# Four-layer graph neural network with edge messages, normalisation and node update

A Trainium2 kernel in raw Bass, and a series of changes to it. Each change is traced through the code, then its result is given.

The kernel scatters 50000 edges into record tables ordered by destination and by source, and runs four message layers over 55 groups of eight tiles each. In a layer, Pool gathers node rows by indirect DMA, TensorE forms products and column sums in PSUM, ScalarE builds the factors and copies PSUM to SBUF, and VectorE multiplies, reduces and keeps the running sums. In layer 2 a root term is computed beside the messages: rows of `h` are transposed, passed through ScalarE into `rootT`, multiplied by `Wroot` into `psR`, and added to `x` by VectorE. A final node update over seven chunks uses all the engines and ends with a residual sum. Everything is ordered by explicit semaphores, most of which count one step per group, per tile or per chunk.

## The inputs

The reference program's inputs, by name, type and shape:

~~~text
x: float32 [100000, 16]
src: int32 [50000]
dst: int32 [50000]
edge_attr_2: float32 [50000, 2]
edge_attr_8: float32 [50000, 8]
edge_weight: float32 [50000]
node_vec1: float32 [100000, 1]
L0_gnn_weight: float32 [16]
L0_gnn_self_loop_weight: float32 []
L1_gnn_weight: float32 [4, 4, 16, 16]
L2_gnn_ln_g_n: float32 [16]
L2_gnn_ln_b_n: float32 [16]
L2_gnn_We_n: float32 [8, 128]
L2_gnn_be_n: float32 [128]
L2_gnn_Wr_n: float32 [16, 8]
L2_gnn_b_n: float32 [8]
L2_gnn_ln_g_r: float32 [16]
L2_gnn_ln_b_r: float32 [16]
L2_gnn_We_r: float32 [8, 128]
L2_gnn_be_r: float32 [128]
L2_gnn_Wr_r: float32 [16, 8]
L2_gnn_b_r: float32 [8]
L3_gnn_W_msg_tp: float32 [16, 8, 16]
L3_gnn_W_msg_lin: float32 [16, 16]
L3_gnn_W_upd_tp: float32 [16, 16, 16]
L3_gnn_W_upd_lin: float32 [16, 16]
~~~

## The kernel

This version passes the check below. Parts that the changes do not touch are left out, as marked.

~~~python
import concourse.bass as bass
from concourse import mybir
from contextlib import ExitStack
P = 128
N, E, D = 100000, 50000, 16
COLS = 784
NPAD = P * COLS
BC = 16
NB = COLS // BC
BW = BC * D
ROWS = 3
JB = 17
NBS = ROWS * JB
JW = JB * 28
CH = 112
NCH = COLS // CH
CW = CH * D
PER = CH // BC
FULL = N // COLS
LAST = N - FULL * COLS
WIDE = FULL // 16 * 16
ET = E // P
REST = E - ET * P
EC = 392
VS, GS = 14, 28
NAT = ET + 1
T = 440
G = 8
GROUPS = T // G
RING = 4
FD, FS = 21, 13
D_EW, D_SRC, D_LO, D_HI, D_REV, D_FWD = 0, 1, 2, 3, 4, 12
S_FWD, S_UV, S_DST, S_LO, S_HI = 0, 8, 10, 11, 12
T2 = 8
A9 = T2 + 1
HALF = 8
ZW = T
BLANKS = 20
EPS = 1e-5
class Steps:
    def __init__(self, eng, sem):
        self.eng, self.sem, self.k = eng, sem, 0
    def did(self, instruction):
        self.k += 1
        instruction.then_inc(self.sem, 1)
    def settle(self):
        self.eng.wait_ge(self.sem, self.k)
def build_gnn(nc, x_in, src_in, dst_in, attr2_in, attr8_in, attr8_rev_in, ew_in, w0_in, slw_in, w1_in,
# ... lines 49 to 52 left out
    ALU, ACT, AX = mybir.AluOpType, mybir.ActivationFunctionType, mybir.AxisListType
    NORM_MSG = float((D * T2) ** -0.5)
    NORM_UPD = float((D * D) ** -0.5)
    NORM_LIN = float(D ** -0.5)
    ctx = ExitStack()
    with ctx:
        def sb(name, shape, dt=f32):
            return ctx.enter_context(nc.sbuf_tensor(name, shape, dt))
        def sem(name):
            return ctx.enter_context(nc.semaphore(name))
        table = nc.dram_tensor("table", (NPAD, D), f32)
        rec_by = [nc.dram_tensor("edges_by_dst", (P * T, FD), f32),
                  nc.dram_tensor("edges_by_src", (P * T, FS), f32)]
        scan = [nc.dram_tensor(f"scan{s}", (P, T * BW), f32) for s in range(2)]
        scan_by_column = nc.dram_tensor("scan_by_column", (P, T * BW), f32)
# ... lines 68 to 102 left out
        def stage(words, dt=f32):
            nonlocal at
            at += words
            ap = x[:, at - words:at]
            return ap.bitcast(dt) if dt != f32 else ap
# ... lines 108 to 111 left out
        OH = h[:, 0:NBS * EC // 2].bitcast(bf16).rearrange("p (j u) -> p j u", j=NBS)
        JG = NBS * GS
# ... lines 114 to 132 left out
        def late(words):
            nonlocal nat_at
            nat_at += words
            return natD[:, nat_at - words:nat_at]
# ... lines 137 to 154 left out
        def sums_at(c, j):
            if c % 2:
                return work[:, 2048 + j * BW:2048 + (j + 1) * BW]
            o = 2048 + j * BW if j < 4 else nat_at - (PER - j) * BW
            return natD[:, o:o + BW]
# ... lines 160 to 164 left out
        psK = ctx.enter_context(nc.psum_tensor("psK", [P, 2048], f32))
        psX = ctx.enter_context(nc.psum_tensor("psX", [P, 2048], f32))
# ... lines 167 to 206 left out
        ed = [{n: sem(f"e{l}_{n}") for n in names if n not in lacks[l]} for l in range(4)]
        gath = [sem(f"gath{k}") for k in range(RING)]
        rec_in = [sem(f"rec{k}") for k in range(RING)]
        run_out = [sem(f"out{p}") for p in range(2)]
        nnames = ("load0", "load1", "scaled", "mixed", "relu", "took", "center", "square", "varsum", "sdev", "norm",
                  "floor", "center2", "square2", "varsum2", "store")
        lacks = [("load0", "load1", "scaled", "mixed", "relu", "took", "floor", "center2", "square2", "varsum2"),
                 ("floor", "center2", "square2", "varsum2"), ("scaled", "mixed", "varsum"),
                 ("scaled", "mixed", "relu", "floor", "center2", "square2", "varsum2")]
        nd = [{n: sem(f"n{l}_{n}") for n in nnames if n not in lacks[l]} for l in range(4)]
        unames = ("load0", "load1", "filled", "emptied", "prod", "used", "half", "preact", "silu", "resid", "done")
        up = {n: sem(f"u_{n}") for n in unames}
        root_s = {n: sem(f"r_{n}") for n in ("rows", "rowsS", "sums", "added")}
        def v3(ap, f=D):
            return ap.rearrange("p (u f) -> p u f", f=f)
        def node_rows(t):
            return t.ap().rearrange("(p c) f -> p (c f)", p=P)
        def slots(s):
            return rec_by[s].ap().rearrange("(p t) f -> p (t f)", p=P)
        def at_chunk(t, c):
            return t[:, c * CW:(c + 1) * CW]
        FIELDS = [FD, FS]
        ORDER = [0, 1, 0, 1]
        LO, HI, ROW = [D_LO, S_LO], [D_HI, S_HI], [D_SRC, S_DST]
        def field(l, k, f, n=1):
            F = FIELDS[ORDER[l]]
            return v3(rec[k][:, 0:G * F], F)[:, :, f:f + n]
        def turns(g, n):
            return g // n + 1
        def past(l, k, n):
            return l * ((GROUPS - k + n - 1) // n)
        def fetched(l, g):
            return 16 * (past(l, g % RING, RING) + turns(g, RING))
        def gathered(l, g):
            return 16 * G * (past(l, g % RING, RING) + turns(g, RING))
        def kept_runs(l, g):
            return 16 * (past(l, g % 2, 2) + turns(g, 2))
        MASKS = 12
        CLEARED = 12
        IDS = 16 * 4
        ATTRS = 16 * 8
        SMALL = 16 * 2
        WEIGHTS = 16 * (2 + 8 * 13)
        LATE = 16 * 9
        NATIVE = 16 * NAT
        def last_run(c):
            return max(GROUPS - 2, (T - 1 - (NB - PER * (c + 1))) // G)
        def landed_run(c):
            return (T - 1 - (NB - PER * (c + 1))) // G
        TWOS = COLS // 8 - GROUPS
        def root_block(g):
            return (2 * g, 2) if g < TWOS else (g + TWOS, 1)
        QUADS = CH // 4
        DEEP = 4
        LAG = DEEP - 1
        PARTS = [(0, 4), (4, 3), (7, 4), (11, 3)]
        def bank_S(c, j):
            return 8 * c + j
        def bank_U(c, j):
            return 8 * c + 4 + j
        def products(q):
            return (wide[q % DEEP].rearrange("p (u k i) -> p u k i", k=D, i=D),
                    halves[q % DEEP].rearrange("p (u k i) -> p u k i", k=D, i=D // 2))
        block = ctx.enter_context(nc.Block())
        @block.sync
        def _(sp):
            def load(o, i, signal):
                sp.dma_start(o, i).then_inc(signal, 16)
            sp.wait_ge(cleared, CLEARED)
            with nc.allow_non_contiguous_dma(reason="the last column of edges and small weights"):
# ... lines 277 to 284 left out
                def empty(s):
                    w = BLANKS * FIELDS[s]
                    sp.dma_start(slots(s).rearrange("p (k w) -> p k w", w=w),
                                 blank[s][:, None, :].to_broadcast([P, T // BLANKS, w]))\
                        .then_inc(zeroed[s], 16)
# ... lines 290 to 316 left out
                for l in range(4):
                    s, e = ORDER[l], ed[l]
                    F = FIELDS[s]
                    def fetch(g):
                        sp.dma_start(rec[g % RING][:, 0:G * F], slots(s)[:, g * (G * F):(g + 1) * (G * F)])\
                            .then_inc(rec_in[g % RING], 16)
                    def keep_run(g):
                        sp.wait_ge(e["run"], G * g + G)
                        to = scan_by_column if l == 3 else scan[l % 2]
                        sp.dma_start(to.ap()[:, g * (G * BW):(g + 1) * (G * BW)], accs[l][g % 2])\
                            .then_inc(run_out[g % 2], 16)
# ... lines 328 to 341 left out
                    def runs_out(g):
                        for q in (g - 1, g):
                            sp.wait_ge(run_out[q % 2], kept_runs(l, q))
                    def last_tiles(c):
                        return [sp.value_load(last[s][0:1, bass.ds(j + c * PER, 1)], min_val=0, max_val=T - 1)
                                for j in range(PER)]
# ... lines 348 to 364 left out
                    tiles = last_tiles(1 if l else 0)
                    sp.wait_ge(e["summed"], GROUPS * 2)
                    if l == 0:
                        sp.wait_ge(e["run"], GROUPS * G)
# ... lines 369 to 382 left out
        def _(pool):
            pool.memset(ident[:, :], 0.0).then_inc(masks, 1)
            pool.memset(lower[:, :], 1.0).then_inc(masks, 1)
            pool.memset(rowmask[:, :], 1.0).then_inc(masks, 1)
            pool.memset(padmask[:, :], 1.0).then_inc(masks, 1)
            pool.memset(allones[:, :], 1.0).then_inc(masks, 1)
            pool.iota(iota1[:, :], pattern=[[1, P]], base=1, channel_multiplier=0,
                      allow_small_or_imprecise_dtypes=True).then_inc(masks, 1)
            pool.iota(iotaT, pattern=[[1, T]], base=0, channel_multiplier=0,
                      allow_small_or_imprecise_dtypes=True).then_inc(masks, 1)
            for s in range(2):
                pool.memset(blank[s], 0.0).then_inc(blanks, 1)
            pool.wait_ge(masks, 4)
            pool.affine_select(out=ident[:, :], in_=ident[:, :], compare_op=ALU.not_equal, fill=1.0, base=0,
                               pattern=[[-1, P]], channel_multiplier=1).then_inc(masks, 1)
# ... lines 398 to 401 left out
            pool.affine_select(out=rowmask[:, :], in_=rowmask[:, :], compare_op=ALU.is_ge, fill=0.0, base=0,
                               pattern=[[-D, 8]], channel_multiplier=1).then_inc(masks, 1)
            pool.wait_ge(masks, MASKS - 1)
            pool.affine_select(out=rowmask[:, :], in_=rowmask[:, :], compare_op=ALU.is_ge, fill=0.0, base=D - 1,
                               pattern=[[D, 8]], channel_multiplier=-1).then_inc(masks, 1)
            pool.wait_ge(blanks, 2)
            for s in range(2):
                pool.iota(v3(blank[s], FIELDS[s])[:, :, ROW[s]].bitcast(i32), pattern=[[39, BLANKS]], base=0,
                          channel_multiplier=780).then_inc(blanks, 1)
            def place(s):
                F, nat = FIELDS[s], (natD, natS)[s]
                pool.wait_ge(zeroed[s], 16)
                pool.wait_ge(copied, 6)
                for v in range(VS):
                    pool.wait_ge(places[s], v + 1)
                    for u in range(v * GS, min(v * GS + GS, NAT)):
                        n = REST if u == ET else P
                        pool.indirect_dma_start(
                            out=rec_by[s].ap(), out_offset=bass.IndirectOffsetOnAxis(ap=pos[s][0:n, u:u + 1], axis=0),
                            in_=nat[0:n, u * F:(u + 1) * F], in_offset=None).then_inc(placed[s], 16)
            place(0)
            for l in range(4):
                e = ed[l]
                used = e[("taken", "outer", "bandT", "bandT")[l]]
                F, f = FIELDS[ORDER[l]], ROW[ORDER[l]]
                pool.wait_ge(nd[l]["store"], 16 * NCH)
                for g in range(GROUPS):
                    k = g % RING
                    pool.wait_ge(rec_in[k], fetched(l, g))
                    if g >= RING:
                        pool.wait_ge(used, g - RING + 1)
                    for u in range(G):
                        pool.indirect_dma_start(
                            out=rows[k][:, u * D:(u + 1) * D], out_offset=None, in_=table.ap(),
                            in_offset=bass.IndirectOffsetOnAxis(
                                ap=rec[k][:, u * F + f:u * F + f + 1].bitcast(i32), axis=0))\
                            .then_inc(gath[k], 16)
                if l == 0:
                    place(1)
            def finish(c):
                xs = x[:, bass.ds(c * CW, CW)]
                pool.wait_ge(up["emptied"], bank_U(c, 3) + 1)
                if c == 0:
                    pool.wait_ge(up["resid"], 1)
                nc.gpsimd.tensor_tensor(xs, xs, tC, ALU.add).then_inc(up["done"], 1)
            def update(c, first):
                for q in range(QUADS):
                    if q == 17 and not first:
                        finish(c - 1)
                    w, hf = products(q)
                    pool.wait_ge(up["used"], c * QUADS + (q + 1))
                    nc.gpsimd.tensor_tensor(hf, w[:, :, :, 0:8], w[:, :, :, 8:16], ALU.add).then_inc(up["half"], 1)
            update(0, True)
            for c in range(1, NCH):
                update(c, False)
        @block.tensor
        def _(pe):
            pe.wait_ge(masks, MASKS)
            def count(s):
                if s:
                    pe.wait_ge(kept, 1)
                for w, ps in ((allones, psX), (lower, psK)):
# ... lines 464 to 471 left out
                pe.wait_ge(places[s], VS)
                nc.tensor.transpose(psK[:, 0:P], first128, ident[:, :]).then_inc(firstT, 1)
                pe.wait_ge(hits, s + 1)
                nc.tensor.matmul(psK[:, 512:512 + T], onesf, hitT, start=True, stop=True).then_inc(firstT, 1)
            count(0)
            count(1)
            pe.wait_ge(kept, 2)
            for l in range(4):
# ... lines 480 to 489 left out
                def sums_of(q, tiles):
                    par = q % 2
                    for t in tiles:
                        o = t * BW
                        lo = at_lo[par][:, t * P:(t + 1) * P]
                        if l == 3:
                            for half in range(2):
                                k = nc.tensor.matmul(psK[:, o + half * P:o + (half + 1) * P],
                                                     spread[par][:, o + half * P:o + (half + 1) * P], lo,
                                                     start=True, stop=True)
                        else:
                            k = nc.tensor.matmul(psK[:, o:o + BW], lo, spread[par][:, o:o + BW], start=True, stop=True)
                        if t % 4 == 3:
                            k.then_inc(e["summed"], 1)
                def sums(q, half):
                    if half == 0:
                        pe.wait_ge(e["spread"], q + 1)
                        pe.wait_ge(e["lo"], q + 1)
                    if q:
                        pe.wait_ge(e["run"], q * G + (4 * half + 4 - G))
                    sums_of(q, range(4 * half, 4 * half + 4))
                def late_product(g, m):
                    s, row, high, w = parts[m]
                    if g == 1:
                        pe.wait_ge(e["used"], m + 1)
                    elif g > 1:
                        pe.wait_ge(e["run"], (g - 2) * G + 2 * (m - 1))
                    nc.tensor.matmul(psK[:, (m - 2) * 512:(m - 2) * 512 + w.shape[1]],
                                     featT[row:row + high, s * P:(s + 1) * P], w[row:row + high, :],
                                     start=True, stop=True).then_inc(e["prod"], 1)
                def upper_sums(g):
                    pe.wait_ge(e["spread"], g)
                    pe.wait_ge(e["lo"], g)
                    if g > 1:
                        pe.wait_ge(e["run"], (g - 1) * G)
                    sums_of(g - 1, range(4, 8))
                def lower_sums(g):
                    for b in range(2):
                        pe.wait_ge(e["used"], g * n + 3 + b)
                        sums_of(g - 1, (2 * b, 2 * b + 1))
                def product(g, m):
                    s, row, high, w = parts[m]
                    if g:
                        pe.wait_ge(e["used"], (g - 1) * n + (m + 1))
                    nc.tensor.matmul(psP[m % 2][:, 0:w.shape[1]], featT[row:row + high, s * P:(s + 1) * P],
                                     w[row:row + high, :],
                                     start=True, stop=True).then_inc(e["prod"], 1)
                def root_rows(g):
                    pe.wait_ge(root_s["rows"], g + 1)
                    for b in range(root_block(g)[1]):
                        nc.tensor.transpose(psT[:, 256 + b * P:256 + (b + 1) * P], rootH[:, b * P:(b + 1) * P],
                                            ident[:, :])
                def root_products(g):
                    pe.wait_ge(root_s["rowsS"], g + 1)
                    if g:
                        pe.wait_ge(root_s["added"], g)
                    for b in range(root_block(g)[1]):
                        for s in range(2):
                            kk = nc.tensor.matmul(psR[:, b * P:(b + 1) * P],
                                                  rootT[:, (2 * s + b) * P:(2 * s + b + 1) * P],
                                                  Wroot[s], start=s == 0, stop=s == 1)
                    kk.then_inc(root_s["sums"], 1)
                def outer_products(g):
                    pe.wait_ge(e["outer"], g + 1)
                    for m in range(4):
                        a = nc.tensor.transpose(psT[:, m * P:(m + 1) * P], outer[:, m * P:(m + 1) * P], ident[:, :])
                    a.then_inc(e["bandT"], 1)
                    pe.wait_ge(e["bandS"], g + 1)
                    if g:
                        pe.wait_ge(e["used"], g)
                    for m in range(4):
                        a = nc.tensor.matmul(psP[0][:, m * P:(m + 1) * P], outerT[:, m * P:(m + 1) * P], W1[:, 0:P],
                                             start=True, stop=True)
                    a.then_inc(e["prod"], 1)
                for g in range(GROUPS):
                    k = g % RING
# ... lines 566 to 593 left out
            def next_bank(n):
                if n >= 4:
                    pe.wait_ge(up["emptied"], n - 3)
                return (n % 4) * 512
            def silu_rows(c, j):
                pe.wait_ge(up["silu"], 2 * c + (1 + j // 2))
                o = next_bank(bank_S(c, j))
                b0, nb = PARTS[j]
                for b in range(nb):
                    k = nc.tensor.transpose(psK[:, o + b * P:o + (b + 1) * P], tC[:, (b0 + b) * P:(b0 + b + 1) * P],
                                            ident[:, :])
                k.then_inc(up["filled"], 1)
            def step_update(c, j):
                o = next_bank(bank_U(c, j))
                b0, nb = PARTS[j]
                for b in range(nb):
                    k = nc.tensor.matmul(psK[:, o + b * P:o + (b + 1) * P],
                                         siluT[:, (b0 + b) * P:(b0 + b + 1) * P], Wfin, start=True, stop=True)
                k.then_inc(up["filled"], 1)
            def step(c, first):
                for q in range(QUADS):
# ... lines 615 to 619 left out
                    if q == 0:
                        pe.wait_ge(up[f"load{c % 2}"], (c // 2 + 1) * (16 * PER))
                    if not first or q >= 2:
                        pe.wait_ge(up["used"], c * QUADS + (q - 1))
                    for j in range(2):
                        b, m = q // 2, 2 * (q % 2) + j
                        of = sums_at(c, b // 2)[:, (b % 2) * P:(b % 2 + 1) * P]
                        k = nc.tensor.matmul(psQ[q % 2][:, j * 512:(j + 1) * 512], of,
                                             W4[:, m * 512:(m + 1) * 512], start=True, stop=True)
                    k.then_inc(up["prod"], 1)
            step(0, True)
            for c in range(1, NCH):
# ... lines 632 to 637 left out
        def _(act):
            S = nc.scalar
            act.wait_ge(attrs_in, ATTRS)
            nd_, ns_ = v3(natD[:, :], FD), v3(natS[:, :], FS)
            S.activation(nd_[:, :, D_REV:D_REV + T2], v3(r8_s, T2)[:, 0:NAT, :], ACT.Copy).then_inc(copied, 1)
            S.activation(nd_[:, :, D_FWD + 1:D_FWD + A9], v3(a8_s, T2)[:, 0:NAT, :], ACT.Copy).then_inc(copied, 1)
            S.activation(nd_[:, :, D_EW], ew_s[:, 0:NAT], ACT.Copy).then_inc(copied, 1)
            S.activation(ns_[:, :, S_FWD:S_FWD + T2], v3(a8_s, T2)[:, 0:NAT, :], ACT.Copy).then_inc(copied, 1)
            S.activation(ns_[:, :, S_UV:S_UV + 2], v3(a2_s, 2)[:, 0:NAT, :], ACT.Copy).then_inc(copied, 1)
            var = small[:, CH:2 * CH]
            total2, sdev2 = small2[:, 2 * CH:3 * CH], small2[:, 3 * CH:4 * CH]
            def square(n, c, which=""):
                act.wait_ge(n["center" + which], c + 1)
                S.activation(sq2 if which else sq[c % 2], at_chunk(h, c), ACT.Square).then_inc(n["square" + which], 1)
            def root(n, c):
                act.wait_ge(n["varsum"], c + 1)
                S.activation(sdevs[c % 2], var, ACT.Sqrt, bias=eps[:, :], scale=1.0 / D).then_inc(n["sdev"], 1)
            def store(n, c):
                act.wait_ge(n["norm"], c + 1)
                act.dma_start(at_chunk(node_rows(table), c), at_chunk(h, c)).then_inc(n["store"], 16)
            def nodes(l):
                n = nd[l]
                def scaled(c):
                    if c:
                        act.wait_ge(n["took"], c)
                    S.activation(mixb, at_chunk(h, c), ACT.Copy, scale=slw1[:, :]).then_inc(n["scaled"], 1)
                def relu(c):
                    act.wait_ge(n["mixed"], c + 1)
                    S.activation(mixb, mixb, ACT.Relu).then_inc(n["relu"], 1)
                def odd_sums(c):
                    for q in (last_run(c) - 1, last_run(c)):
                        act.wait_ge(run_out[q % 2], kept_runs(0, q))
                    if c >= 2:
                        act.wait_ge(n["mixed"], c - 1)
                    for j in range(0, PER):
                        t = act.value_load(last[0][0:1, bass.ds(j + c * PER, 1)], min_val=0, max_val=T - 1)
                        act.dma_start(tin[1][:, bass.ds(j * BW, BW)], scan[0].ap()[:, bass.ds(t * BW, BW)])\
                            .then_inc(n["load1"], 16)
                if l == 2:
                    def root2(c):
                        act.wait_ge(n["varsum2"], c + 1)
                        S.activation(sdev2, total2, ACT.Sqrt).then_inc(n["sdev"], 1)
                    for c in range(NCH + 2):
                        if c >= 2:
                            root2(c - 2)
                        if c < NCH:
                            square(n, c)
                            if c:
                                act.wait_ge(n["center2"], c)
                            S.activation(uA, at_chunk(h, c), ACT.Relu).then_inc(n["relu"], 1)
                        if 1 <= c <= NCH:
# ... lines 689 to 692 left out
                if l == 1:
                    act.wait_ge(ed[0]["run"], GROUPS * G)
                    scaled(0)
                    act.wait_ge(ed[0]["summed"], GROUPS * 2)
                    odd_sums(1)
                for c in range(NCH + 1):
# ... lines 699 to 710 left out
            def edges(l):
                e = ed[l]
                def hat_factors(g):
                    k = g % RING
                    act.wait_ge(rec_in[k], fetched(l, g))
                    hv = hats[g % 2][:, :].rearrange("p (u c n) -> p u c n", c=2, n=4)
                    for m in range(4):
                        a = S.activation(hv[:, :, :, m], field(l, k, S_UV, 2), ACT.Abs, scale=1.5,
                                         bias=hatb[:, m:m + 1])
                    a.then_inc(e["hatsraw"], 1)
                    act.wait_ge(e["hatsraw"], g + 1)
                    S.activation(hats[g % 2][:, :], hats[g % 2][:, :], ACT.Relu, scale=-1.0, bias=one[:, :])\
                        .then_inc(e["hats"], 1)
                def partition_of(g):
                    to = at_lo[g % 2]
                    act.wait_ge(rec_in[g % RING], fetched(l, g))
                    if g >= 2:
                        act.wait_ge(e["summed"], (g - 1) * 2)
                    for t in range(G):
                        a = S.activation(to[:, t * P:(t + 1) * P], iota1[:, :], ACT.Abs,
                                         bias=field(l, g % RING, LO[ORDER[l]])[:, t, :])
                    a.then_inc(e["abs"], 1)
                    act.wait_ge(e["abs"], g + 1)
                    S.activation(to, to, ACT.Relu, scale=-1.0, bias=one[:, :]).then_inc(e["lo"], 1)
                def root_rows(g):
                    o, nb = root_block(g)
                    S.activation(rootH[:, 0:nb * P], h[:, o * P:(o + nb) * P], ACT.Copy).then_inc(root_s["rows"], 1)
                def features(g):
                    act.wait_ge(e["bandT"], g + 1)
                    if l == 1:
                        S.activation(outerT, psT, ACT.Copy).then_inc(e["bandS"], 1)
                        return
                    ps = psT[:, (g % 2) * P:(g % 2 + 1) * P]
                    if l == 2:
                        for s in range(2):
                            a = S.activation(featT[:, s * P:(s + 1) * P], ps, ACT.Relu,
                                             scale=gains[s][:, :], bias=shifts[s][:, :])
                    else:
                        a = S.activation(featT[:, 0:P], ps, ACT.Copy)
                    a.then_inc(e["bandS"], 1)
                    if l == 2:
                        w = root_block(g)[1] * P
                        for s in range(2):
                            a = S.activation(rootT[:, 2 * s * P:2 * s * P + w], psT[:, 256:256 + w], ACT.Relu,
                                             scale=gains[s][:, :], bias=shifts[s][:, :])
                        a.then_inc(root_s["rowsS"], 1)
                        if g + 1 < GROUPS:
                            root_rows(g + 1)
                if l == 1:
                    hat_factors(0)
                elif l == 2:
                    root_rows(0)
                for g in range(GROUPS):
                    if l:
                        features(g)
# ... lines 766 to 768 left out
                    if l == 3:
                        act.wait_ge(e["preact"], g + 1)
                        S.activation(raw[g % 2], basis, ACT.Silu, scale=NORM_MSG).then_inc(e["silu"], 1)
            def expand():
                act.wait_ge(weights, WEIGHTS)
# ... lines 774 to 796 left out
            HW = CW // 2
            def emptied(n, out, j, scale=1.0):
                act.wait_ge(up["filled"], n + 1)
                b0, nb = PARTS[j]
                o = (n % 4) * 512
                return S.activation(out[:, b0 * P:(b0 + nb) * P], psK[:, o:o + nb * P], ACT.Copy, scale=scale)\
                    .then_inc(up["emptied"], 1)
            def silu(c, half):
                act.wait_ge(up["preact"], 2 * c + (half + 1))
                S.activation(tC[:, half * HW:(half + 1) * HW], tD[:, half * HW:(half + 1) * HW], ACT.Silu,
                             scale=NORM_UPD).then_inc(up["silu"], 1)
            def move(c, j):
                emptied(bank_S(c, j), siluT, j)
            def take_update(c, j):
                emptied(bank_U(c, j), tC, j, NORM_LIN)
            def store_out(c):
                for a, b in ((0, WIDE), (WIDE, FULL)):
                    act.dma_start(out[a * COLS:b * COLS, :].rearrange("(p c) f -> p (c f)", c=COLS)
                                  [:, bass.ds(c * CW, CW)], x[a:b, bass.ds(c * CW, CW)]).then_inc(stored, 16)
            def step(c, first):
                if not first:
# ... lines 818 to 824 left out
                if not first:
                    act.wait_ge(up["done"], c)
                silu(c, 0)
                if not first:
# ... lines 829 to 845 left out
        def _(dve):
            V = nc.vector
            own = Steps(dve, dve_step)
            def clear(t, value=0.0):
                V.memset(t, value).then_inc(cleared, 1)
# ... lines 851 to 866 left out
            def bc(ap, f=D):
                return ap[:, :, None].to_broadcast([P, ap.shape[1], f])
# ... lines 869 to 888 left out
            def sort(s):
# ... lines 890 to 900 left out
                A, B, C, I = tiny
# ... lines 902 to 904 left out
                def b4(t):
                    return t.rearrange("p (b j) -> p b j", b=ROWS)
# ... lines 907 to 959 left out
            def load_wait(n, c):
                dve.wait_ge(n[f"load{c % 2}"], 16 * PER * (c // 2 + 1))
            def mean_of(t, m):
                own.did(V.tensor_reduce(m, v3(t), AX.X, ALU.add))
            def center(t, m, c, done):
                V.scalar_tensor_tensor(v3(at_chunk(h, c)), bc(m), -1.0 / D, v3(t), ALU.mult, ALU.add).then_inc(done, 1)
# ... lines 966 to 969 left out
                def mix(c):
                    load_wait(n, c)
                    dve.wait_ge(n["scaled"], c + 1)
                    V.tensor_tensor(mixb, mixb, tin[c % 2], ALU.add).then_inc(n["mixed"], 1)
# ... lines 974 to 1036 left out
            def edges(l):
                s, e = ORDER[l], ed[l]
                acc = accs[l]
                def columns(g):
                    dve.wait_ge(rec_in[g % RING], fetched(l, g))
                    own.did(V.tensor_tensor(v3(at_hi[g % 2][:, :], BC), iota16[:, None, :].to_broadcast([P, G, BC]),
                                            field(l, g % RING, HI[s]).to_broadcast([P, G, BC]), ALU.is_equal))
                def spread_out(g):
                    par = g % 2
                    V.tensor_tensor(spread[par].rearrange("p (u c f) -> p u c f", c=BC, f=D),
                                    v3(at_hi[par][:, :], BC)[:, :, :, None].to_broadcast([P, G, BC, D]),
                                    v3(raw[par])[:, :, None, :].to_broadcast([P, G, BC, D]), ALU.mult)\
                        .then_inc(e["spread"], 1)
                def run(q):
                    par = q % 2
                    for t in range(G):
                        if l == 2:
                            if t == 0:
                                dve.wait_ge(e["summed"], q * 2 + 2)
                        elif t % 4 == 0:
                            dve.wait_ge(e["summed"], q * 2 + (t // 4 + 1))
                        if t == 0 and q >= 2:
                            dve.wait_ge(run_out[par], kept_runs(l, q - 2))
                        if t or q:
                            dve.wait_ge(e["run"], q * G + t)
# ... lines 1062 to 1065 left out
                def hat_of(k, coordinate):
                    return hats[k % 2][:, :].rearrange("p (u c n) -> p u c n", c=2, n=4)[:, :, coordinate, :]
                def outer_rows(g):
                    k = g % RING
                    dve.wait_ge(e["hats"], g + 1)
                    dve.wait_ge(gath[k], gathered(l, g))
                    V.tensor_tensor(outer.rearrange("p (u b i) -> p u b i", b=4, i=D),
                                    v3(rows[k][:, :])[:, :, None, :].to_broadcast([P, G, 4, D]),
                                    hat_of(k, 1)[:, :, :, None].to_broadcast([P, G, 4, D]), ALU.mult)\
                        .then_inc(e["outer"], 1)
                def messages(g):
                    k, par = g % RING, g % 2
                    if l == 0:
                        dve.wait_ge(gath[k], gathered(l, g))
                        V.tensor_tensor(v3(raw[par]), v3(rows[k][:, :]),
                                        field(l, k, D_EW).to_broadcast([P, G, D]), ALU.mult).then_inc(e["taken"], 1)
                        columns(g)
                        dve.wait_ge(e["taken"], g + 1)
                        own.did(V.tensor_tensor(v3(raw[par]), v3(raw[par]),
                                                w0[:, None, :].to_broadcast([P, G, D]), ALU.mult))
                    elif l == 1:
                        columns(g)
                        dve.wait_ge(e["prod"], g + 1)
                        V.tensor_tensor(prod[:, 0:512].rearrange("p (u o a) -> p u o a", o=D, a=4),
                                        psP[0].rearrange("p (u o a) -> p u o a", o=D, a=4),
                                        hat_of(k, 0)[:, :, None, :].to_broadcast([P, G, D, 4]), ALU.mult)\
                            .then_inc(e["used"], 1)
                        dve.wait_ge(e["used"], g + 1)
                        own.did(V.tensor_reduce(v3(raw[par]), prod[:, 0:512].rearrange("p (u o a) -> p u o a", o=D, a=4),
                                                AX.X, ALU.add))
                        if g + 1 < GROUPS:
                            outer_rows(g + 1)
                    elif l == 2:
                        columns(g)
                        for m in range(4):
                            side, q = m // 2, m % 2
                            dve.wait_ge(e["prod"], g * 4 + (m + 1))
                            at = field(l, k, D_REV if side else D_FWD, A9)[:, 4 * q:4 * q + 4, None, :]
                            V.tensor_tensor(prod[:, m * 288:(m + 1) * 288]
                                            .rearrange("p (u o t) -> p u o t", o=HALF, t=A9),
                                            product_at[m][:, 0:288].rearrange("p (u o t) -> p u o t", o=HALF, t=A9),
                                            at.to_broadcast([P, 4, HALF, A9]), ALU.mult).then_inc(e["used"], 1)
                        dve.wait_ge(e["used"], g * 4 + 4)
                        dve.wait_ge(root_s["sums"], g + 1)
                        for side in range(2):
                            own.did(V.tensor_reduce(v3(raw[par])[:, :, side * HALF:(side + 1) * HALF],
                                                    prod[:, side * 576:(side + 1) * 576]
                                                    .rearrange("p (u o t) -> p u o t", o=HALF, t=A9), AX.X, ALU.add))
                    else:
                        columns(g)
                        for m in range(2):
                            dve.wait_ge(e["prod"], g * 2 + (m + 1))
                            V.tensor_tensor(prod[:, m * 512:(m + 1) * 512].rearrange("p (u h j) -> p u h j", h=D, j=T2),
                                            psP[m % 2].rearrange("p (u h j) -> p u h j", h=D, j=T2),
                                            field(l, k, S_FWD, T2)[:, 4 * m:4 * m + 4, None, :]
                                            .to_broadcast([P, 4, D, T2]), ALU.mult).then_inc(e["used"], 1)
                        dve.wait_ge(e["used"], g * 2 + 2)
                        V.tensor_reduce(v3(basis), prod[:, 0:1024].rearrange("p (u h j) -> p u h j", h=D, j=T2),
                                        AX.X, ALU.add).then_inc(e["preact"], 1)
                def root(g):
                    o, nb = root_block(g)
                    xs = x[:, o * P:(o + nb) * P]
                    dve.wait_ge(root_s["sums"], g + 1)
                    V.tensor_tensor(xs, xs, psR[:, 0:nb * P], ALU.add).then_inc(root_s["added"], 1)
                    dve.wait_ge(root_s["added"], g + 1)
                    V.tensor_tensor(v3(xs), v3(xs), bias16[:, None, :].to_broadcast([P, nb * 8, D]), ALU.add)
                if l == 1:
                    dve.wait_ge(placed[1], NATIVE)
                own.did(V.memset(acc[1][:, (G - 1) * BW:G * BW], 0.0))
                own.settle()
                if l == 1:
                    outer_rows(0)
                def residual(g):
                    o, nb = root_block(g)
                    xs, hs = [t[:, o * P:(o + nb) * P] for t in (x, h)]
                    k = V.tensor_tensor(xs, xs, hs, ALU.add)
                    if g == GROUPS - 1:
                        k.then_inc(up["resid"], 1)
                for g in range(GROUPS):
                    messages(g)
# ... lines 1146 to 1179 left out
            def halved(c, q):
                dve.wait_ge(up["half"], c * QUADS + (q + 1))
                k = V.tensor_reduce(v3(tD[:, 64 * q:64 * q + 64]), products(q)[1], AX.X, ALU.add)
                if (q + 1) % (QUADS // 2) == 0:
                    k.then_inc(up["preact"], 1)
            def update(c, first):
                for q in range(QUADS):
                    if first and q == 2:
                        dve.wait_ge(run_out[1], kept_runs(3, GROUPS - 2))
                    dve.wait_ge(up["prod"], c * QUADS + (q + 1))
                    V.tensor_tensor(products(q)[0], psQ[q % 2].rearrange("p (u k i) -> p u k i", k=D, i=D),
                                    v3(h[:, bass.ds(c * CW + 64 * q, 64)])[:, :, None, :].to_broadcast([P, 4, D, D]),
                                    ALU.mult).then_inc(up["used"], 1)
                    if q >= LAG:
                        if q == LAG and not first:
                            dve.wait_ge(up["silu"], 2 * c - 1)
                        if q == LAG + QUADS // 2 and not first:
                            dve.wait_ge(up["silu"], 2 * c)
                        halved(c, q - LAG)
                    elif not first:
                        halved(c - 1, QUADS + q - LAG)
# ... lines 1201 to 1205 left out
            for j, (b0, nb) in enumerate(PARTS):
                n = bank_U(NCH - 1, j)
                dve.wait_ge(up["filled"], n + 1)
                xs = x[:, (NCH - 1) * CW + b0 * P:(NCH - 1) * CW + (b0 + nb) * P]
                o = (n % 4) * 512
                k = V.scalar_tensor_tensor(xs, psK[:, o:o + nb * P], NORM_LIN, xs, ALU.mult, ALU.add)
            k.then_inc(up["done"], 1)
_INS = ["x", "src", "dst", "edge_attr_2", "edge_attr_8", "edge_attr_8_reversed", "edge_weight", "L0_gnn_weight",
        "L0_gnn_self_loop_weight", "L1_gnn_weight", "L2_gnn_ln_g_n", "L2_gnn_ln_b_n", "L2_gnn_We_n",
# ... lines 1215 to 1217 left out
def kernel(**inputs):
# ... lines 1219 to 1225 left out
    for name in _INS:
# ... lines 1227 to 1229 left out
        args.append(nc.dram_tensor(f"in_{name}_dram", a.shape, _mybir.dt.from_np(a.dtype), kind="ExternalInput").ap())
    out = nc.dram_tensor("out_0_dram", (N, D), _mybir.dt.float32, kind="ExternalOutput").ap()
# ... lines 1232 to 1235 left out
~~~

## The check

Each version is built for the chip and then run in the instruction-level simulator with its race detector on. The run must end, and the outputs must be finite and agree with the reference within bounds. A version can fail by a data race (a PSUM bank conflict among them), a semaphore race, a deadlock, NaN or inf, wrong values, a read of memory that it has not written, or a refusal by the build. The simulator fills memory that was never written with NaN and refuses most reads of bytes that still belong to an earlier tile.

## Change 1, to the kernel above

This one passes the check and is taken as given; some later changes start from it.

~~~diff
--- before.py
+++ after.py
@@ -216,7 +216,7 @@
         nd = [{n: sem(f"n{l}_{n}") for n in nnames if n not in lacks[l]} for l in range(4)]
         unames = ("load0", "load1", "filled", "emptied", "prod", "used", "half", "preact", "silu", "resid", "done")
         up = {n: sem(f"u_{n}") for n in unames}
-        root_s = {n: sem(f"r_{n}") for n in ("rows", "rowsS", "sums", "added")}
+        root_s = {n: sem(f"r_{n}") for n in ("rows", "rowsS", "seeded", "sums", "added")}
         def v3(ap, f=D):
             return ap.rearrange("p (u f) -> p u f", f=f)
         def node_rows(t):
~~~

## Change 2, on top of change 1

This one passes the check and is taken as given; some later changes start from it.

~~~diff
--- before.py
+++ after.py
@@ -547,7 +547,7 @@
                         for s in range(2):
                             kk = nc.tensor.matmul(psR[:, b * P:(b + 1) * P],
                                                   rootT[:, (2 * s + b) * P:(2 * s + b + 1) * P],
-                                                  Wroot[s], start=s == 0, stop=s == 1)
+                                                  Wroot[s], start=False, stop=s == 1, skip_group_check=True)
                     kk.then_inc(root_s["sums"], 1)
                 def outer_products(g):
                     pe.wait_ge(e["outer"], g + 1)
@@ -750,6 +750,10 @@
                     a.then_inc(e["bandS"], 1)
                     if l == 2:
                         w = root_block(g)[1] * P
+                        if g:
+                            act.wait_ge(root_s["added"], g)
+                        S.activation(v3(psR[:, 0:w]), bias16[:, None, :].to_broadcast([P, w // D, D]), ACT.Copy)\
+                            .then_inc(root_s["seeded"], 1)
                         for s in range(2):
                             a = S.activation(rootT[:, 2 * s * P:2 * s * P + w], psT[:, 256:256 + w], ACT.Relu,
                                              scale=gains[s][:, :], bias=shifts[s][:, :])
@@ -1101,16 +1105,15 @@
                             side, q = m // 2, m % 2
                             dve.wait_ge(e["prod"], g * 4 + (m + 1))
                             at = field(l, k, D_REV if side else D_FWD, A9)[:, 4 * q:4 * q + 4, None, :]
-                            V.tensor_tensor(prod[:, m * 288:(m + 1) * 288]
-                                            .rearrange("p (u o t) -> p u o t", o=HALF, t=A9),
+                            V.tensor_tensor(prod[:, 0:G * D * A9]
+                                            .rearrange("p (u s o t) -> p s u o t", s=2, o=HALF, t=A9)
+                                            [:, side, 4 * q:4 * q + 4, :, :],
                                             product_at[m][:, 0:288].rearrange("p (u o t) -> p u o t", o=HALF, t=A9),
                                             at.to_broadcast([P, 4, HALF, A9]), ALU.mult).then_inc(e["used"], 1)
                         dve.wait_ge(e["used"], g * 4 + 4)
                         dve.wait_ge(root_s["sums"], g + 1)
-                        for side in range(2):
-                            own.did(V.tensor_reduce(v3(raw[par])[:, :, side * HALF:(side + 1) * HALF],
-                                                    prod[:, side * 576:(side + 1) * 576]
-                                                    .rearrange("p (u o t) -> p u o t", o=HALF, t=A9), AX.X, ALU.add))
+                        own.did(V.tensor_reduce(raw[par], prod[:, 0:G * D * A9].rearrange("p (n t) -> p n t", t=A9),
+                                                AX.X, ALU.add))
                     else:
                         columns(g)
                         for m in range(2):
@@ -1127,8 +1130,6 @@
                     xs = x[:, o * P:(o + nb) * P]
                     dve.wait_ge(root_s["sums"], g + 1)
                     V.tensor_tensor(xs, xs, psR[:, 0:nb * P], ALU.add).then_inc(root_s["added"], 1)
-                    dve.wait_ge(root_s["added"], g + 1)
-                    V.tensor_tensor(v3(xs), v3(xs), bias16[:, None, :].to_broadcast([P, nb * 8, D]), ALU.add)
                 if l == 1:
                     dve.wait_ge(placed[1], NATIVE)
                 own.did(V.memset(acc[1][:, (G - 1) * BW:G * BW], 0.0))
~~~

## Change 3, on top of change 2

~~~diff
--- before.py
+++ after.py
@@ -540,9 +540,8 @@
                         nc.tensor.transpose(psT[:, 256 + b * P:256 + (b + 1) * P], rootH[:, b * P:(b + 1) * P],
                                             ident[:, :])
                 def root_products(g):
+                    pe.wait_ge(root_s["seeded"], g + 1)
                     pe.wait_ge(root_s["rowsS"], g + 1)
-                    if g:
-                        pe.wait_ge(root_s["added"], g)
                     for b in range(root_block(g)[1]):
                         for s in range(2):
                             kk = nc.tensor.matmul(psR[:, b * P:(b + 1) * P],
~~~

The change makes `root_products` wait for `seeded` in place of its own wait on `added`. Two things are to be checked: whether `seeded` at `g + 1` implies that VectorE has finished reading the previous group's sums from `psR`, and whether `seeded` reaches `g + 1` without depending on the matmuls of `root_products(g)`.

In `features(g)`, ScalarE runs `act.wait_ge(root_s["added"], g)` for `g` above 0, then the Copy into `v3(psR[:, 0:w])` that carries `.then_inc(root_s["seeded"], 1)`. There is one such Copy per group, 55 in all. ScalarE's queue is strict FIFO and increments fire on completion (the Trainium skill, "PSUM — Partial Sum Buffer"). A count of `g + 1` thus means that group `g`'s seed has finished, and it started only with `added` at `g`. That increment sits on the `tensor_tensor` of `root(g - 1)` that reads `psR[:, 0:nb * P]`, so the new wait carries that read with it.

The seed stands before the `rootT` activations whose last one increments `rowsS`. `root_products(g)` already waits for `rowsS` at `g + 1`, so `seeded` adds no dependence. Its chain runs through `added` at `g` and `sums` at `g` to `root_products(g - 1)`, one group back; group 0 has no `added` wait. TensorE's program order is unchanged, and only TensorE changes the written bits, so the accumulation onto the seed is unchanged.

Verdict: it passes the check.

Result: the version passed the check.

## Change 4, to the kernel above

~~~diff
--- before.py
+++ after.py
@@ -441,13 +441,15 @@
             def finish(c):
                 xs = x[:, bass.ds(c * CW, CW)]
                 pool.wait_ge(up["emptied"], bank_U(c, 3) + 1)
-                if c == 0:
-                    pool.wait_ge(up["resid"], 1)
+                pool.wait_ge(up["resid"], c + 1)
                 nc.gpsimd.tensor_tensor(xs, xs, tC, ALU.add).then_inc(up["done"], 1)
             def update(c, first):
+                xs = x[:, bass.ds(c * CW, CW)]
                 for q in range(QUADS):
                     if q == 17 and not first:
                         finish(c - 1)
+                    if q == 21:
+                        nc.gpsimd.tensor_tensor(xs, xs, h[:, bass.ds(c * CW, CW)], ALU.add).then_inc(up["resid"], 1)
                     w, hf = products(q)
                     pool.wait_ge(up["used"], c * QUADS + (q + 1))
                     nc.gpsimd.tensor_tensor(hf, w[:, :, :, 0:8], w[:, :, :, 8:16], ALU.add).then_inc(up["half"], 1)
@@ -499,8 +501,7 @@
                                                      start=True, stop=True)
                         else:
                             k = nc.tensor.matmul(psK[:, o:o + BW], lo, spread[par][:, o:o + BW], start=True, stop=True)
-                        if t % 4 == 3:
-                            k.then_inc(e["summed"], 1)
+                        k.then_inc(e["summed"], 1)
                 def sums(q, half):
                     if half == 0:
                         pe.wait_ge(e["spread"], q + 1)
~~~

The change adds `h` into `x` by chunk in Pool's `update`, makes `finish` wait on `resid` per chunk, and increments `summed` after every tile. Two things are to be checked: whether every wait on `e["summed"]` still covers the tiles it guards at the new count, and whether each element of `x` receives `h` once, given VectorE's `residual(g)`.

`sums_of` now attaches `k.then_inc(e["summed"], 1)` to every `t`, so a group of `G = 8` tiles gives 8 increments instead of 2. `partition_of(g)` still waits for `e["summed"]` at `(g - 1) * 2`, then overwrites `at_lo[g % 2]`, whose slices were the `lo` operands of group `g - 2`. For `g = 2` in layer 0 the threshold is 2, and the matmuls of group 0 at `t = 0` and `t = 1` supply it.

ScalarE then writes `to[:, t * P:(t + 1) * P]` for each `t`. Columns 0:256 are covered by the count. Columns 256:384 are read by group 0's matmul at `t = 2`, and that read is not covered; the other wait that `partition_of` runs in front of it, on `rec_in`, counts a record DMA. The Abs at `t = 2` races with that read. `run(q)` keeps thresholds of two per group too.

At the second place, `residual(g)` still adds `hs` to `xs`, and `update` adds `h` again at `q == 21`, so `x` receives `h` twice. Pool's `update` follows all four layers, so layer 0's race is met first.

Verdict: it fails with a data race.

Result: the version failed with a data race.

~~~text
RaceCondition: Single-core race (core 0)
WRITE(work) without proper synchronization with prior op READ(work) which is PE instruction #175, but this WRITE is only synchronized with PE instructions through #174.
Prior Instruction I-12495 :  PE Matmult out=[dt.float32@psK_set+512:[[2048, 128], [1, 256]]] in=[dt.float32@work_set+2560:[[9216, 128], [1, 256]], dt.float32@work_set+256:[[9216, 128], [1, 128]]] start_tensor_calc=True stop_tensor_calc=True tile_size=(128, 128) tile_position=(0, 0)  update:S[e0_summed]++1
Current Instruction I-18613 : ACT Activation out=[dt.float32@work_set+256:[[9216, 128], [1, 128]]] in=[dt.float32@iota1_set:[[128, 128], [1, 128]], dt.float32@rec2_set+44:[[168, 128], [1, 1]], 1, 0] func=ActivationFunctionType.Abs 
~~~

## Change 5, on top of change 1

~~~diff
--- before.py
+++ after.py
@@ -1107,10 +1107,8 @@
                                             at.to_broadcast([P, 4, HALF, A9]), ALU.mult).then_inc(e["used"], 1)
                         dve.wait_ge(e["used"], g * 4 + 4)
                         dve.wait_ge(root_s["sums"], g + 1)
-                        for side in range(2):
-                            own.did(V.tensor_reduce(v3(raw[par])[:, :, side * HALF:(side + 1) * HALF],
-                                                    prod[:, side * 576:(side + 1) * 576]
-                                                    .rearrange("p (u o t) -> p u o t", o=HALF, t=A9), AX.X, ALU.add))
+                        own.did(V.tensor_reduce(raw[par], prod[:, 0:G * D * A9].rearrange("p (n t) -> p n t", t=A9),
+                                                AX.X, ALU.add))
                     else:
                         columns(g)
                         for m in range(2):
@@ -1127,8 +1125,6 @@
                     xs = x[:, o * P:(o + nb) * P]
                     dve.wait_ge(root_s["sums"], g + 1)
                     V.tensor_tensor(xs, xs, psR[:, 0:nb * P], ALU.add).then_inc(root_s["added"], 1)
-                    dve.wait_ge(root_s["added"], g + 1)
-                    V.tensor_tensor(v3(xs), v3(xs), bias16[:, None, :].to_broadcast([P, nb * 8, D]), ALU.add)
                 if l == 1:
                     dve.wait_ge(placed[1], NATIVE)
                 own.did(V.memset(acc[1][:, (G - 1) * BW:G * BW], 0.0))
~~~

The change replaces the two per-side reductions of `prod` by one reduction into the whole of `raw[par]`, and removes the addition of `bias16` in `root`. Two things are to be checked: whether the order in which the four products fill `prod` matches the edge-and-feature order of `raw[par]`, and whether `bias16` still reaches `x` by another route.

Product `m` has `side, q = m // 2, m % 2` and still lands in `prod[:, m * 288:(m + 1) * 288]` as `(u o t)`, four edges by 8 outputs by 9 terms. With `u` counted over all eight edges, the terms start at column 576 * side + 72 * u + 9 * o. The new reduction views `prod` as `(n t)`, so this sum goes to column 64 * side + 8 * u + o of `raw[par]`. `spread_out` reads `v3(raw[par])`, where the same value belongs at 16 * u + 8 * side + o.

The two agree only for edge 0 with side 0 and edge 7 with side 1, 16 of 128 columns. Column 8 should hold edge 0, feature 8, and receives edge 1, feature 0. In each of the 55 groups of layer 2, 112 columns are misplaced.

For `bias16`, `root` now adds only `psR`, and the matmul with `start=s == 0` overwrites `psR`, so that sum carries no bias. This is a second fault of the same layer. The final comparison meets both together, and the misplaced messages alone make the output wrong.

Verdict: it gives wrong values.

Result: the version gave wrong values.

~~~text
output 0 (100000, 16): relative error 8.880e-01 (under 2e-2 is asked for); farthest at (0, 8): -16.4688720703125 for -84.4629898071289
~~~

## Change 6, on top of change 2

~~~diff
--- before.py
+++ after.py
@@ -540,14 +540,13 @@
                         nc.tensor.transpose(psT[:, 256 + b * P:256 + (b + 1) * P], rootH[:, b * P:(b + 1) * P],
                                             ident[:, :])
                 def root_products(g):
+                    pe.wait_ge(root_s["seeded"], g + 1)
                     pe.wait_ge(root_s["rowsS"], g + 1)
-                    if g:
-                        pe.wait_ge(root_s["added"], g)
                     for b in range(root_block(g)[1]):
                         for s in range(2):
                             kk = nc.tensor.matmul(psR[:, b * P:(b + 1) * P],
                                                   rootT[:, (2 * s + b) * P:(2 * s + b + 1) * P],
-                                                  Wroot[s], start=False, stop=s == 1, skip_group_check=True)
+                                                  Wroot[s], start=s == 0, stop=s == 1)
                     kk.then_inc(root_s["sums"], 1)
                 def outer_products(g):
                     pe.wait_ge(e["outer"], g + 1)
@@ -1130,6 +1129,8 @@
                     xs = x[:, o * P:(o + nb) * P]
                     dve.wait_ge(root_s["sums"], g + 1)
                     V.tensor_tensor(xs, xs, psR[:, 0:nb * P], ALU.add).then_inc(root_s["added"], 1)
+                    dve.wait_ge(root_s["added"], g + 1)
+                    V.tensor_tensor(v3(xs), v3(xs), bias16[:, None, :].to_broadcast([P, nb * 8, D]), ALU.add)
                 if l == 1:
                     dve.wait_ge(placed[1], NATIVE)
                 own.did(V.memset(acc[1][:, (G - 1) * BW:G * BW], 0.0))
~~~

The change restores `start=s == 0` on the root matmuls and the `bias16` addition in `root`, and makes `root_products` wait on `seeded` instead of `added`. Two things are to be checked: whether `seeded` at `g + 1` orders the matmuls after VectorE's read of the previous `psR`, and whether `bias16` enters `x` once with the seed still written.

`features(g)` has ScalarE wait for `added` at `g`, when `g` is above 0, before it writes the seed into `psR[:, 0:w]` and increments `seeded`. One seed is issued per group on an in-order queue, so `seeded` at `g + 1` means that seed `g` is complete and that `added` had reached `g`. The g-th increment of `added` is on VectorE's addition in `root(g - 1)`, the instruction that reads `psR`. TensorE's matmuls therefore come after both that read and the seed. The seed precedes the activations that give `rowsS`, already waited for, so no circle arises.

The seed fills `w = root_block(g)[1] * P` columns, and the loop over `b` covers the same blocks. With `start=s == 0` the first matmul of each block overwrites its columns whatever the written bits say (the Trainium skill, "PSUM — Partial Sum Buffer"), and `s = 1` adds to that product. No seed value survives. The restored `V.tensor_tensor` adds `bias16[:, None, :]` to `nb * 8` rows of `D = 16`, which is all `nb * 128` columns, once per group, after its wait on `added` at `g + 1`.

Verdict: it passes the check.

Result: the version passed the check.
